# Carrying the scan state across chunks: the state buffer, its carry path and the semaphores around them

A Trainium2 kernel in raw Bass, reviewed for correctness before it was run.

## The reference

~~~python
import numpy as np
import jax
import jax.numpy as jnp
def _softmax(x, axis=-1):
    return jax.nn.softmax(x, axis=axis)
def _gelu(x):
    return jax.nn.gelu(x, approximate=True)
def _silu(x):
    return jax.nn.silu(x)
def _sigmoid(x):
    return jax.nn.sigmoid(x)
def _layernorm(x, axis=-1, eps=1e-05):
    m = jnp.mean(x, axis=axis, keepdims=True)
    v = jnp.var(x, axis=axis, keepdims=True)
    return (x - m) / jnp.sqrt(v + eps)
def _scatter_add(tgt, idx, src, axis=0):
    return tgt.at[idx].add(src)
def _segment_sum(src, seg, n):
    return jax.ops.segment_sum(src, seg, n)
kernel_name = 'mk_seq_postln_d1_jaxref_r4_5884d6'
def setup_inputs(seed: int=0):
    np.random.seed(seed)
    _w = jnp.asarray
    def _L0_attn_setup():
        import jax, jax.numpy as jnp
        import numpy as np
        D_MODEL = 256
        N_STATE = 16
        D_INNER = 2 * D_MODEL
        DT_RANK = (D_MODEL + 15) // 16
        K_CONV = 4
        B, L = (1, 256)
        def _causal_dw_conv(x, w, b):
            K = w.shape[1]
            xp = jnp.pad(x, ((0, 0), (K - 1, 0), (0, 0)))
            Lx = x.shape[1]
            out = b
            for k in range(K):
                out = out + xp[:, k:k + Lx, :] * w[:, k]
            return out
        def _selective_scan(u, delta, A, Bm, Cm, D):
            dA = jnp.exp(delta[..., None] * A)
            dBu = delta[..., None] * Bm[:, :, None, :] * u[..., None]
            dA_t = jnp.moveaxis(dA, 1, 0)
            dBu_t = jnp.moveaxis(dBu, 1, 0)
            C_t = jnp.moveaxis(Cm, 1, 0)
            def step(h, inp):
                dA_i, dBu_i, C_i = inp
                h = dA_i * h + dBu_i
                y = jnp.einsum('bdn,bn->bd', h, C_i)
                return (h, y)
            h0 = jnp.zeros(u.shape[:1] + A.shape, dtype=u.dtype)
            _, ys = jax.lax.scan(step, h0, (dA_t, dBu_t, C_t))
            y = jnp.moveaxis(ys, 0, 1)
            return y + u * D
        key = jax.random.key(seed)
        ks = jax.random.split(key, 9)
        s = lambda fan_in: 1.0 / np.sqrt(fan_in)
        x = jax.random.normal(ks[0], (B, L, D_MODEL), dtype=jnp.float32)
        W_in = jax.random.normal(ks[1], (D_MODEL, 2 * D_INNER), dtype=jnp.float32) * s(D_MODEL)
        conv_w = jax.random.normal(ks[2], (D_INNER, K_CONV), dtype=jnp.float32) * s(K_CONV)
        conv_b = jnp.zeros((D_INNER,), dtype=jnp.float32)
        W_x = jax.random.normal(ks[3], (D_INNER, DT_RANK + 2 * N_STATE), dtype=jnp.float32) * s(D_INNER)
        W_dt = jax.random.normal(ks[4], (DT_RANK, D_INNER), dtype=jnp.float32) * s(DT_RANK)
        b_dt = jax.random.normal(ks[5], (D_INNER,), dtype=jnp.float32) * 0.01
        A_log = jnp.log(jnp.broadcast_to(jnp.arange(1, N_STATE + 1, dtype=jnp.float32), (D_INNER, N_STATE)))
        D = jnp.ones((D_INNER,), dtype=jnp.float32)
        W_out = jax.random.normal(ks[6], (D_INNER, D_MODEL), dtype=jnp.float32) * s(D_INNER)
        return {'x': x, 'W_in': W_in, 'conv_w': conv_w, 'conv_b': conv_b, 'W_x': W_x, 'W_dt': W_dt, 'b_dt': b_dt, 'A_log': A_log, 'D': D, 'W_out': W_out}
    _L0_attn_in = _L0_attn_setup()
    def _L0_ffn_setup():
        import jax, jax.numpy as jnp
        import numpy as np
        DIM = 256
        HIDDEN = 768
        SCALE = 1.0 / 127.0
        def _dequant(w_int, dtype):
            return w_int.astype(dtype) * jnp.asarray(SCALE, dtype)
        key = jax.random.key(seed)
        k_x, k_g, k_u, k_d = jax.random.split(key, 4)
        x = jax.random.normal(k_x, (4, 512, DIM), dtype=jnp.float32)
        w_gate = jax.random.randint(k_g, (HIDDEN, DIM), -127, 128, dtype=jnp.int32)
        w_up = jax.random.randint(k_u, (HIDDEN, DIM), -127, 128, dtype=jnp.int32)
        w_down = jax.random.randint(k_d, (DIM, HIDDEN), -127, 128, dtype=jnp.int32)
        return {'x': x, 'w_gate': w_gate, 'w_up': w_up, 'w_down': w_down}
    _L0_ffn_in = _L0_ffn_setup()
    _d = {'L0_attn_x': _L0_attn_in['x'], 'L0_attn_W_in': _L0_attn_in['W_in'], 'L0_attn_conv_w': _L0_attn_in['conv_w'], 'L0_attn_conv_b': _L0_attn_in['conv_b'], 'L0_attn_W_x': _L0_attn_in['W_x'], 'L0_attn_W_dt': _L0_attn_in['W_dt'], 'L0_attn_b_dt': _L0_attn_in['b_dt'], 'L0_attn_A_log': _L0_attn_in['A_log'], 'L0_attn_D': _L0_attn_in['D'], 'L0_attn_W_out': _L0_attn_in['W_out'], 'L0_ffn_w_gate': _L0_ffn_in['w_gate'], 'L0_ffn_w_up': _L0_ffn_in['w_up'], 'L0_ffn_w_down': _L0_ffn_in['w_down']}
    _x0 = _d['L0_attn_x']
    _d['L0_attn_x'] = jax.random.normal(jax.random.fold_in(jax.random.key(seed), 1), (4, 2048, 256), dtype=_x0.dtype)
    del _x0
    return _d
def reference(L0_attn_x, L0_attn_W_in, L0_attn_conv_w, L0_attn_conv_b, L0_attn_W_x, L0_attn_W_dt, L0_attn_b_dt, L0_attn_A_log, L0_attn_D, L0_attn_W_out, L0_ffn_w_gate, L0_ffn_w_up, L0_ffn_w_down):
    def _L0_attn_ref(x, W_in, conv_w, conv_b, W_x, W_dt, b_dt, A_log, D, W_out):
        import jax, jax.numpy as jnp
        import numpy as np
        D_MODEL = 256
        N_STATE = 16
        D_INNER = 2 * D_MODEL
        DT_RANK = (D_MODEL + 15) // 16
        K_CONV = 4
        B, L = (1, 256)
        def _causal_dw_conv(x, w, b):
            K = w.shape[1]
            xp = jnp.pad(x, ((0, 0), (K - 1, 0), (0, 0)))
            Lx = x.shape[1]
            out = b
            for k in range(K):
                out = out + xp[:, k:k + Lx, :] * w[:, k]
            return out
        def _selective_scan(u, delta, A, Bm, Cm, D):
            dA = jnp.exp(delta[..., None] * A)
            dBu = delta[..., None] * Bm[:, :, None, :] * u[..., None]
            dA_t = jnp.moveaxis(dA, 1, 0)
            dBu_t = jnp.moveaxis(dBu, 1, 0)
            C_t = jnp.moveaxis(Cm, 1, 0)
            def step(h, inp):
                dA_i, dBu_i, C_i = inp
                h = dA_i * h + dBu_i
                y = jnp.einsum('bdn,bn->bd', h, C_i)
                return (h, y)
            h0 = jnp.zeros(u.shape[:1] + A.shape, dtype=u.dtype)
            _, ys = jax.lax.scan(step, h0, (dA_t, dBu_t, C_t))
            y = jnp.moveaxis(ys, 0, 1)
            return y + u * D
        silu = jax.nn.silu
        x_and_res = x @ W_in
        x_in, res = jnp.split(x_and_res, 2, axis=-1)
        x_conv = silu(_causal_dw_conv(x_in, conv_w, conv_b))
        x_dbl = x_conv @ W_x
        dt, Bm, Cm = jnp.split(x_dbl, [DT_RANK, DT_RANK + N_STATE], axis=-1)
        delta = jax.nn.softplus(dt @ W_dt + b_dt)
        A = -jnp.exp(A_log)
        y = _selective_scan(x_conv, delta, A, Bm, Cm, D)
        return y * silu(res) @ W_out
    def _L0_ffn_ref(x, w_gate, w_up, w_down):
        import jax, jax.numpy as jnp
        import numpy as np
        DIM = 256
        HIDDEN = 768
        SCALE = 1.0 / 127.0
        def _dequant(w_int, dtype):
            return w_int.astype(dtype) * jnp.asarray(SCALE, dtype)
        wg = _dequant(w_gate, x.dtype)
        wu = _dequant(w_up, x.dtype)
        wd = _dequant(w_down, x.dtype)
        gate = jnp.einsum('bsd,hd->bsh', x, wg)
        up = jnp.einsum('bsd,hd->bsh', x, wu)
        h = jax.nn.silu(gate) * up
        return jnp.einsum('bsh,dh->bsd', h, wd)
    x = L0_attn_x
    x = _layernorm(x + _L0_attn_ref(x, L0_attn_W_in, L0_attn_conv_w, L0_attn_conv_b, L0_attn_W_x, L0_attn_W_dt, L0_attn_b_dt, L0_attn_A_log, L0_attn_D, L0_attn_W_out), axis=-1)
    x = _layernorm(x + _L0_ffn_ref(x, L0_ffn_w_gate, L0_ffn_w_up, L0_ffn_w_down), axis=-1)
    return x
_drawn_inputs = setup_inputs
def setup_inputs(seed=0):
    import zlib
    import numpy as np
    out = dict(_drawn_inputs(seed))
    spreads = {'L0_attn_conv_b': (0.0, 0.1), 'L0_attn_D': (1.0, 0.2)}
    factors = {'L0_attn_b_dt': 8.0}
    for name, (base, spread) in spreads.items():
        noise = np.random.default_rng([zlib.crc32(name.encode()), seed]).standard_normal(out[name].shape)
        drawn = base * np.exp(spread * noise) if base else spread * noise
        out[name] = jnp.asarray(drawn.astype(out[name].dtype))
    for name, factor in factors.items():
        out[name] = (out[name] * factor).astype(out[name].dtype)
    return out
~~~

## The kernel before

This version passed the check below.

Parts that the change does not touch are left out, as marked.

~~~python
from contextlib import ExitStack
import numpy as np
import concourse.bass as bass
from concourse import mybir
F32 = mybir.dt.float32
F32R = mybir.dt.float32r
F16 = mybir.dt.float16
I32 = mybir.dt.int32
ALU = mybir.AluOpType
ACT = mybir.ActivationFunctionType
P = 128
T = 512
TT = T // P
KCONV = 4
HALO = KCONV - 1
LN_EPS = 1e-5
W_SCALE = 1.0 / 127.0
EXP_SET = "natural_log_exp_and_others"
SILU_SET = "silu_and_others"
FILL_AT = {"xin2": (2, 2), "xin3": (5, 7), "yt0": (6,), "yt1": (9,), "conv0": (10,), "o0": (10, 10, 13, 13),
           "o1": (13, 13, 14, 14), "conv1": (14,), "o2": (17, 17, 17, 18), "o3": (18, 18, 18, 18), "conv2": (19,),
           "res0": (20, 20), "res1": (23, 24), "x1t0": (26,), "conv3": (26,), "x1t1": (28,), "res2": (31, 31),
# ... lines 23 to 28 left out
FILLS = list(FILL_AT)
FRONT = ("xin", "conv", "res", "dtb", "ct", "dt")
BANK = {"xin2": 1, "xin3": 0, "yt0": 1, "yt1": 1, "conv0": 0, "o0": 1, "o1": 0, "conv1": 1, "o2": 1, "o3": 0,
# ... lines 32 to 35 left out
F_FILLS = sorted((name for name in FILLS if name.rstrip("0123456789") in FRONT), key=lambda name: FILL_AT[name][-1])
K_FILLS = sorted((name for name in FILLS if name not in F_FILLS), key=lambda name: FILL_AT[name][-1])
NK = len(K_FILLS)
K_AT = {name: n for n, name in enumerate(K_FILLS)}
FILL_BANKS = 2
EARLY_FILL = {"xin0": (0, 0), "xin1": (1, 3), "xin2": (5, 5), "xin3": (7, 7), "conv0": (4,), "conv1": (8,),
              "conv2": (14,), "conv3": (21,)}
EARLY_READ = {"xin0": 1, "xin1": 4, "xin2": 8, "xin3": 9, "conv0": 5.5, "conv1": 10, "conv2": 15, "conv3": 23}
UPPER = LOWER = 2
TURN_AT, WEIGH_AT, ADD_AT, BACK_AT = (4, 4, 6, 7), (5, 7), (5, 7), (7, 9)
GT = 4
READ_AT = {"xin0": -6.5, "conv0": 13.5, "res0": 25, "xin1": 2, "conv1": 16, "res1": 26, "xin2": 4.5, "conv2": 23,
# ... lines 48 to 52 left out
BEAT = {"soft exp": [48.5, 51, 56.5, 56.5], "soft ln": [49, 51.5, 57, 59.5], "add u": [52, 55, 60, 63],
# ... lines 54 to 57 left out
FIRST_FILLS = ["xin0", "xin1", "xin2", "xin3", "conv2", "conv0", "conv1", "conv3", "dtb", "dt0", "dt1", "ct", "dt2", "dt3"]
FIRST_RES = ["o0", "o1", "o2", "o3"]
FIRST_CONVS = [2, 0, 1, 3]
DIAGONAL = FIRST_CONVS[0]
WARM = 20
CAST_AT, WEIGHT_PARTS = 13, 9
FIRST_AT = {name: n for n, name in enumerate(FIRST_FILLS)}
FIRST_BANKS = FILL_BANKS + 4
assert sorted(FIRST_FILLS + ["res0", "res1", "res2", "res3"]) == sorted(F_FILLS)
STORE_AT = max(int(BEAT["norm"][1][-1]) + 1 - 64, 0)
AHEAD = 2
DBU = 4
HOLD = (0, 3)
SILUS = sorted(int(BEAT[name][0]) for name in ("silu uz", "silu gate"))
assert all(start <= BEAT[name][1] <= int(start) + AHEAD + 0.5 for name in ("silu uz", "silu gate") for start in BEAT[name][:1])
assert not [at for kind in ("soft exp", "soft ln", "rstd") for at in BEAT[kind] for start, end in (BEAT["silu uz"], BEAT["silu gate"])
            if start < at % 64 <= end]
SAVE_AT = 3
assert all(b - a > AHEAD + 1 for a, b in zip(SILUS, SILUS[1:]))
assert all(len(at) == TT and at[-1] <= BEAT["rstd"][n] for n, at in enumerate(BEAT["square"]))
AFTER_SILU = [start + AHEAD + 1 for start in SILUS]
HELD = {start + 1 + HOLD[n]: start + AHEAD for n, start in enumerate(SILUS) if HOLD[n]}
assert all(last < product < 64 and product - last <= DBU for product, last in HELD.items())
SLOTS = (0, 0.5)
def due(names, beat):
    return [name for name in names if READ_AT[name] == beat]
def fill_at(c, name):
# ... lines 85 to 91 left out
def state_due(at, i, beat):
    n, off = divmod(beat - at, 4)
    if off:
        return None
    return (i, n) if n >= 0 else (i - 1, n + 16)
def in_steps(at, beat, first, last):
    return not (first if beat < at else last)
def rows_due(kind, which, beat):
# ... lines 100 to 102 left out
def mamba_swiglu(nc, x, x_t, w_in, conv_w, conv_b, w_x, w_dt, b_dt, a_log, d_skip, w_out, w_gate_t, w_up_t,
                 w_down_t, out):
    rows, DM = x.shape
    DI = w_out.shape[0]
    NS = a_log.shape[1]
    R = w_dt.shape[0]
    HID = w_down_t.shape[0]
    SEQ = 2048
    NCH = rows // T
    PER_SEQ = SEQ // T
    KK, DB, HB = DM // P, DI // P, HID // P
    NH = NS * DB
    NUP, NLOW = NS * UPPER, NS * LOWER
    NSUM = (NS - 1) * LOWER
    HALF = UPPER * P
    DP = DB // 2
    PIECE = 2
    NB = NS // PIECE
    assert conv_w.shape == (P, DI // (P // KCONV))
    assert PER_SEQ == 4
    assert DB == TT == UPPER + LOWER == 4 and KK == 2 and HB == 6 and NS == 16 and R == 16
    XB, XC = 32, 64
    XD = P
    GROUP = P // KCONV
    GROUPS = P // GROUP
    x_flat = x.rearrange("r d -> (r d)")
    out_flat = out.rearrange("r d -> (r d)")
    xt_v = x_t.rearrange("(k p) s -> p k s", p=P)
    b_rows = nc.dram_tensor("b_rows", [2, NS, T], F32, kind="Internal").ap()
    with ExitStack() as ctx:
        def sb(name, shape, dt=F32):
            return ctx.enter_context(nc.sbuf_tensor(name, shape, dt))
        def bank(name):
            return ctx.enter_context(nc.psum_tensor(name, [P, T], F32))
        def sem(name):
            return ctx.enter_context(nc.semaphore(name))
# ... lines 139 to 147 left out
        ones_row, eps_s = consts[:, 2 * DB:2 * DB + 1], consts[:, 2 * DB + 1:2 * DB + 2]
        a_s = sb("a_s", [P, DB, NS])
        diag_d = sb("diag_d", [P, DB, P])
        taps = sb("taps", [P, DB, GROUPS, GROUP])
        ident = sb("ident", [P, P])
        xt_s = sb("xt_s", [P, KK, T])
        xin = sb("xin", [P, DB, HALO + T + HALO])
        xs = sb("xs", [P, GROUPS, T])
        u = sb("u", [P, 2, DB, T])
        z = sb("z", [P, 2, DB, T])
        delta = sb("delta", [P, 2, DB, T])
        du = sb("du", [P, 2, DB, T])
        xd = sb("xd", [XD, T])
        ct = sb("ct", [P, 2, TT, NS])
        brep = sb("brep", [P, 2, PIECE, T])
        dbu = sb("dbu", [P, DBU, T])
        da_ahead = sb("da_ahead", [P, AHEAD, T])
        h = sb("h", [P, 2, DB, T + 1])
        carry = sb("carry", [P, NS, DB])
        acc = sb("acc", [P, 2, LOWER, DI])
        gt = sb("gt", [P, GT, DI])
        eye = gt[:, 0, 0:GROUP]
        convw_s = gt[:, 1, 0:DB * GROUPS].rearrange("p (m g) -> p m g", m=DB)
        direct_w = gt[:, 3, 0:KCONV]
        direct_d = gt[:, 2, :].rearrange("p (k d) -> p k d", k=KCONV)
        kb = sb("kb", [P, HB, T])
        xr = sb("xr", [P, 2, TT, DM])
        x1t = sb("x1t", [P, 2, KK, T], F32R)
        stats = sb("stats", [P, 10, TT])
        row_sum = stats[:, 0:2, :]
        neg_mean, sq, rstd, nmr = [stats[:, n:n + 2, :] for n in range(2, 10, 2)]
        da = [bank(f"da{n}") for n in range(2)]
        ht_upper, ht_lower = bank("ht_upper"), bank("ht_lower")
        y_upper = [bank(f"y_upper{n}") for n in range(2)]
        fill_banks = [bank(f"fill{n}") for n in range(FILL_BANKS)]
        win_loaded, res_loaded = sem("win_loaded"), sem("res_loaded")
        conv_loaded, w_loaded = sem("conv_loaded"), sem("w_loaded")
        small_loaded = sem("small_loaded")
        ones_set, wdt_zero = sem("ones_set"), sem("wdt_zero")
        ident_zero, ident_ready, tiles_set = sem("ident_zero"), sem("ident_ready"), sem("tiles_set")
        taps_ready, a_exp, a_ready, w_ready = sem("taps_ready"), sem("a_exp"), sem("a_ready"), sem("w_ready")
        da_ready, dbu_ready, h_ready = sem("da_ready"), sem("dbu_ready"), sem("h_ready")
        upper_turned, lower_turned = sem("upper_turned"), sem("lower_turned")
        gt_ready, gt_back, upper_done = sem("gt_ready"), sem("gt_back"), sem("upper_done")
        acc_begun, acc_done = sem("acc_begun"), sem("acc_done")
        carry_saved, zeros_set = sem("carry_saved"), sem("zeros_set")
        first_loaded = [sem(f"first_loaded{m}") for m in range(DB)]
        direct_loaded, direct_ready = sem("direct_loaded"), sem("direct_ready")
        eye_ready, xs_loaded = sem("eye_ready"), sem("xs_loaded")
        xt_loaded, xin_ready = sem("xt_loaded"), sem("xin_ready")
        xin_filled, conv_filled, res_filled, dt_filled = [sem(f"{name}_filled") for name in ("xin", "conv", "res", "dt")]
        res_raw, conv_raw, u_ready, z_ready = sem("res_raw"), sem("conv_raw"), sem("u_ready"), sem("z_ready")
        first_res_ready, first_res_raw = sem("first_res_ready"), sem("first_res_raw")
        first_b_ready, rows_set = sem("first_b_ready"), sem("rows_set")
        xd_ready, ct_ready, dt_abs = sem("xd_ready"), sem("ct_ready"), sem("dt_abs")
# ... lines 203 to 229 left out
        def tap_rows(c, m, rows):
            if isinstance(c, int) and c == 0 and m:
                return h[rows, m // 2, :, 0:T]
            return xs[rows, :, :]
        def after(eng, semaphore, value):
            if not isinstance(value, int) or value > 0:
                eng.wait_ge(semaphore, value)
# ... lines 237 to 248 left out
        def ahead(beat):
            for start in SILUS:
                if start < beat <= start + AHEAD:
                    return beat - start - 1
            return None
        spare = da + fill_banks + [ht_upper, ht_lower] + y_upper
        DA0, DA1, FILL0, FILL1, HT0, HT1, TURN, YF = range(8)
        TAIL = {"y2": DA0, "y3": DA1, "o0": FILL1, "o1": HT0, "o2": HT1, "x0": YF, "o3": TURN,
# ... lines 257 to 259 left out
        LAST, LPAR = NCH - 1, (NCH - 1) % 2
        HALFT = T // 2
        NPAIR = HB // 2
        def tail_bank(name):
            return spare[TAIL[name]]
        def wait_tail(eng, name):
            eng.wait_ge(tail_filled, list(TAIL).index(name) + 1)
        def tile(t):
            return slice(t * P, (t + 1) * P)
        def half_of(t):
            return slice(t * HALFT, (t + 1) * HALFT)
        def tail_high(t):
            return h[:, 0, t, HALFT:T].bitcast(F16).rearrange("p (k t) -> p k t", k=KK)
        def steps(step):
            for i in range(NCH):
                step(i, i % 2)
        @block.sync
        def _(sp):
            def load_xt(c):
                sp.dma_start(xt_place(c), xt_v[:, :, bass.ds(c * T, T)]).then_inc(xt_loaded, 16)
            def tokens(flat, start):
# ... lines 281 to 294 left out
            def write_b(c):
                for half in range(2):
                    after(sp, b_loaded[half], 8 * NB * (c - 1))
                after(sp, xd_ready, 2 * c + 2)
                sp.dma_start(b_rows[c % 2, :, :], xd[XB:XB + NS, :]).then_inc(b_written, 16)
            def spread_b(c, p, later=0):
                if p == 0:
# ... lines 302 to 316 left out
            sp.dma_start(wx_s[:, :, 0:R], w_x_v[:, :, 0:R]).then_inc(small_loaded, 16)
            sp.dma_start(wx_s[:, :, XB:XB + NS], w_x_v[:, :, R:R + NS]).then_inc(small_loaded, 16)
            sp.dma_start(wx_s[:, :, XC:XC + NS], w_x_v[:, :, R + NS:R + 2 * NS]).then_inc(small_loaded, 16)
            sp.wait_ge(wdt_zero, 1)
            sp.dma_start(wdt_s[0:R, :], w_dt).then_inc(small_loaded, 16)
# ... lines 322 to 381 left out
        def _(pe):
# ... lines 383 to 405 left out
            def wait_bank(c, name):
                if (c, name) in held_before and held_before[c, name]:
                    pe.wait_ge(*taken(*held_before[c, name]))
                elif (c, name) in held_before:
                    wait_first([n for n in FIRST_FILLS if front_bank(0, n) is front_bank(c, name)][-1])
                elif FIRST_AT[name] >= FIRST_BANKS:
                    wait_first(FIRST_FILLS[FIRST_AT[name] - FIRST_BANKS])
# ... lines 413 to 467 left out
            def turn_sum(c, name, par, pair):
# ... lines 469 to 477 left out
                mm.then_inc(kp_ready, 1)
            def turn_onto(dst, block, last):
                return nc.tensor.matmul(dst, lhsT=block, rhs=ident[:, :], is_transpose=True, start=False, stop=last,
                                        skip_group_check=True)
            def skip(bank, par, m, times, begins):
                nc.tensor.matmul(bank[:, m % 2 * HALF:(m % 2 + 1) * HALF], diag_d[:, m, :], u[:, par, m, times],
                                 start=begins, stop=False, skip_group_check=True)
            def out_proj(c, name, t, m):
                pe.wait_ge(upper_done if t < UPPER else lower_done, c * DP + m // 2 + 1)
                if m == 0:
                    wait_bank(c, name)
# ... lines 489 to 560 left out
                    if name in F_FILLS:
                        for c, now in fronts(i, beat, NCH):
                            for part, at in enumerate(fill_at(c, name)):
                                if at == now:
                                    fill_front(c, name, part)
                    elif i > 0:
                        for part, at in enumerate(FILL_AT[name]):
                            if at == beat:
                                fill_back(i - 1, name, part)
            def turn(bank, n, t):
                for m in range(DB):
                    mm = nc.tensor.transpose(bank[:, m * P:(m + 1) * P], h[:, n % 2, m, t * P:(t + 1) * P], ident[:, :])
                return mm
            def turn_upper(i, n, k):
                pe.wait_ge(h_ready, i * NH + (n + 1) * DB)
                after(pe, gt_ready, i * NUP + n * UPPER + k)
                turn(ht_upper, n, k).then_inc(upper_turned, 1)
            def turn_lower(i, n, k):
                pe.wait_ge(h_ready, i * NH + (n + 1) * DB)
                before = n * LOWER + k - 1
                if 0 <= before < LOWER:
                    pe.wait_ge(acc_begun, i * LOWER + before + 1)
                else:
                    after(pe, acc_done, i * NSUM + max(before - LOWER + 1, 0))
                turn(ht_lower, n, UPPER + k).then_inc(lower_turned, 1)
            def turn_back(i, par, n, k):
                if n == 0 and k == 0:
                    after(pe, upper_copied, i * DP)
                pe.wait_ge(gt_ready, i * NUP + n * UPPER + k + 1)
                for m in range(DB):
                    mm = nc.tensor.matmul(y_upper[m // 2][:, (m % 2) * HALF + k * P:(m % 2) * HALF + (k + 1) * P],
                                          lhsT=gt[:, (n * UPPER + k) % GT, m * P:(m + 1) * P], rhs=ident[:, :],
                                          is_transpose=True, start=(n == 0 and k == 0 and m % 2 == 0),
                                          stop=(n == NS - 1 and k == UPPER - 1 and m % 2 == 1),
                                          skip_group_check=True)
                mm.then_inc(gt_back, 1)
                if k == 0 and 0 < n <= DB:
                    skip(y_upper[(n - 1) // 2], par, n - 1, slice(0, HALF), False)
            def turns(i, par, beat, first, last):
                for j, at in enumerate(TURN_AT + BACK_AT):
                    due_now = state_due(at, i, beat)
                    if due_now is None or not in_steps(at, beat, first, last):
                        continue
                    c, n = due_now
# ... lines 605 to 610 left out
            def first_b(n):
                nc.tensor.matmul(da[n][:, :], row_of_b(n), xd[:, :],
                                 start=True, stop=True).then_inc(first_b_ready, 1)
            pe.wait_ge(ident_ready, 1)
            for n in range(WARM):
                nc.tensor.transpose(da[1][:, n % TT * P:(n % TT + 1) * P], ident[:, :], ident[:, :])
            pe.wait_ge(win_loaded, 16)
            for m in range(DB):
                for k in range(KK):
                    in_proj(0, f"xin{m}", m, k)
            pe.wait_ge(taps_ready, DB * GROUPS)
            pe.wait_ge(rows_set, PIECE)
            pe.wait_ge(small_loaded, 16 * 7)
            pe.wait_ge(tiles_set, 5)
            pe.wait_ge(diag_ready, DB)
            direct_conv()
            conv(0, "conv0", 0)
            dt_b(0, 0, 0)
            conv(0, "conv1", 1)
            dt_b(0, 0, 1)
            conv(0, "conv3", 3)
            dt_b(0, 0, 2)
            dt_b(0, 0, 3)
# ... lines 634 to 643 left out
            def step(i, par):
                first, last = [isinstance(i, int) and i == c for c in (0, NCH - 1)]
                if isinstance(i, int) and i == 1:
                    pe.wait_ge(w_loaded, 16 * 4)
# ... lines 648 to 656 left out
            for beat in range(NH):
                if state_due(BACK_AT[1], NCH, beat) == (LAST, NS - 1):
                    pe.wait_ge(h_ready, NCH * NH)
                    for k in range(LOWER):
                        tail_skip(f"y{UPPER + k}", k)
# ... lines 662 to 690 left out
            def tail_down(name, t):
# ... lines 692 to 695 left out
                mm.then_inc(tail_filled, 1)
            pe.wait_ge(h_ready, NCH * NH)
            pe.wait_ge(res2_done, NCH * TT)
            for name in TAIL:
# ... lines 700 to 724 left out
        def _(act):
# ... lines 726 to 871 left out
            def weigh(i, par, n, k):
                if n == 0:
                    act.wait_ge(ct_ready, i + 1)
                act.wait_ge(upper_turned, i * NUP + n * UPPER + k + 1)
                after(act, gt_back, i * NUP + n * UPPER + k + 1 - GT)
                nc.scalar.activation(gt[:, (n * UPPER + k) % GT, :], ht_upper[:, :], ACT.Copy, scale=ct[:, par, k, n:n + 1])\
                    .then_inc(gt_ready, 1)
            def begin_sum(i, par, k):
                act.wait_ge(ct_ready, i + 1)
                act.wait_ge(lower_turned, i * NLOW + k + 1)
                nc.scalar.activation(acc[:, par, k, :], ht_lower[:, :], ACT.Copy, scale=ct[:, par, UPPER + k, 0:1])\
                    .then_inc(acc_begun, 1)
            def sums(i, par, beat, first, last):
                for k in range(2):
                    due_now = state_due(WEIGH_AT[k], i, beat)
                    if due_now is not None and in_steps(WEIGH_AT[k], beat, first, last):
                        c, n = due_now
                        weigh(c, par if beat >= WEIGH_AT[k] else 1 - par, n, k)
                    if beat == ADD_AT[k] and not last:
                        begin_sum(i, par, k)
            for g in range(GROUPS):
                act.dma_start(direct_w[slice(g, P, GROUPS), :],
                              conv_w.rearrange("(j k) n -> n j k", k=KCONV)[DIAGONAL * GROUPS + g],
                              allow_slow_non_contiguous=True).then_inc(direct_loaded, 16)
            nc.scalar.preload_act_table_set(SILU_SET)
            act.wait_ge(conv_loaded, 32)
            act.wait_ge(tiles_set, 5)
            copy(xin[:, :, 0:HALO], xin[:, :, T:T + HALO]).then_inc(xin_ready, 1)
            read_front(0, 0, ["xin0"])
            for m in FIRST_CONVS[1:]:
                act.wait_ge(xin_ready, m + 2)
                for k in range(1, KCONV, 2):
                    act.dma_start(tap_rows(0, m, slice(k, P, KCONV)), xin[:, m, k:k + T]).then_inc(first_loaded[m], 16)
            for m in FIRST_CONVS:
                act.wait_ge(*filled(0, f"conv{m}"))
                nc.scalar.activation(u[:, 0, m, :], front_bank(0, f"conv{m}")[:, :], ACT.Silu,
# ... lines 908 to 918 left out
            def between(i, par, at):
                first, last = i == 0, i == NCH - 1
                if i >= 2:
                    norms(i - 2, par, NH + at)
# ... lines 923 to 980 left out
        def _(pool):
            nc.gpsimd.memset(ident[:, :], 0.0).then_inc(ident_zero, 1)
            pool.wait_ge(ident_zero, 1)
            nc.gpsimd.affine_select(out=ident[:, :], in_=ident[:, :], compare_op=ALU.not_equal, fill=1.0, base=0,
                                    pattern=[[-1, P]], channel_multiplier=1).then_inc(ident_ready, 1)
            pool.wait_ge(ident_ready, 1)
            pool.wait_ge(small_loaded, 16 * 7)
            for m in range(DB):
                nc.gpsimd.tensor_scalar(diag_d[:, m, :], ident[:, :], d_s[:, m:m + 1], None, ALU.mult).then_inc(diag_ready, 1)
            def times_b(i, par, beat):
                n, m = beat // DB, beat % DB
                if n == 0:
                    pool.wait_ge(du_ready, i * DB + m + 1)
                if n % PIECE == 0 and m == 0:
                    piece = n // PIECE
                    pool.wait_ge(b_loaded[piece % 2], 8 * NB * i + 16 * (piece // 2 + 1))
                used = beat - DBU if beat >= DBU else max(b for b in range(NH) if b % DBU == beat) - NH
                after(pool, h_ready, i * NH + max(used, HELD.get(beat, used)) + 1)
                nc.gpsimd.tensor_tensor(dbu[:, beat % DBU, :], du[:, par, m, :],
                                        brep[:, n // PIECE % 2, n % PIECE, :], ALU.mult).then_inc(dbu_ready, 1)
            def cast(n, k):
                if n == 0 and k == 0:
                    pool.wait_ge(w_loaded, 16 * 4)
                if n < 2:
                    third = slice(k * (HID // 3), (k + 1) * (HID // 3))
# ... lines 1006 to 1011 left out
            def shift(c, which):
                pool.wait_ge(mean_ready[which], c + 1)
                pool.wait_ge(rstd_step[which], 2 * (c + 1))
                nc.gpsimd.tensor_tensor(nmr[:, which, :], neg_mean[:, which, :], rstd[:, which, :], ALU.mult)\
                    .then_inc(nmr_ready[which], 1)
            def normalise(c, par, which, t):
                pool.wait_ge(nmr_ready[which], c + 1)
                nc.gpsimd.tensor_scalar(xr[:, par, t, :], xr[:, par, t, :], rstd[:, which, t:t + 1],
                                        nmr[:, which, t:t + 1], ALU.mult, ALU.add)\
                    .then_inc((x1_ready, o_ready)[which], 1)
            def positive_part(c, par, m):
                pool.wait_ge(relu_ready, (c - 1) * DB + m + 1)
                pool.wait_ge(dt_ln, c * DB + m + 1)
                nc.gpsimd.tensor_tensor(delta[:, par, m, :], delta[:, par, m, :], du[:, par, m, :], ALU.add)\
                    .then_inc(delta_ready, 1)
            def times_u(c, par, m):
                pool.wait_ge(u_ready, c)
                pool.wait_ge(delta_ready, c * DB + m + 1)
                nc.gpsimd.tensor_tensor(du[:, par, m, :], delta[:, par, m, :], u[:, par, m, :], ALU.mult)\
                    .then_inc(du_ready, 1)
            def times_z(c, par, k):
                if k < DP:
                    pool.wait_ge(z_ready, c + 1)
                    pool.wait_ge(upper_copied, c * DP + k + 1)
                else:
                    pool.wait_ge(lower_copied, c * DP + k - DP + 1)
                blocks, times = slice(k % DP * 2, k % DP * 2 + 2), slice(0, HALF) if k < DP else slice(HALF, T)
                nc.gpsimd.tensor_tensor(kb[:, blocks, times], kb[:, blocks, times], z[:, par, blocks, times], ALU.mult)\
                    .then_inc(upper_done if k < DP else lower_done, 1)
            def save_carry(i, n, ends):
                start = T - 1 + ends
                nc.gpsimd.tensor_copy(carry[:, n, :], h[:, n % 2, :, start])\
                    .then_inc(carry_saved, 1)
            def step(i, par):
                first, last = [isinstance(i, int) and i == c for c in (0, NCH - 1)]
                ends, ended = [int(c % PER_SEQ == PER_SEQ - 1) for c in (i, i - 1)]
                for beat in range(NH):
                    times_b(i, par, beat)
                    if first and CAST_AT <= beat < CAST_AT + 2 * WEIGHT_PARTS and (beat - CAST_AT) % 2 == 0:
                        cast(*divmod((beat - CAST_AT) // 2, 3))
                    n = beat // DB - 1
                    if beat % DB == SAVE_AT and n >= 0:
                        save_carry(i, n, ends)
                    elif beat == SAVE_AT and not first:
                        save_carry(i - 1, NS - 1, ended)
                    for which in [] if first else tiles_due("shift", beat):
                        shift(i - 1, which)
                    for which in [] if isinstance(i, int) and i < 2 else tiles_due("shift", NH + beat):
                        shift(i - 2, which)
                    for which in range(2):
                        for t in [] if first else rows_due("norm", which, beat):
                            normalise(i - 1, 1 - par, which, t)
                        for t in [] if isinstance(i, int) and i < 2 else rows_due("norm", which, NH + beat):
                            normalise(i - 2, par, which, t)
                    for k in [] if first else tiles_due("times z", beat):
                        times_z(i - 1, 1 - par, k)
                    for m in [] if last else tiles_due("add u", beat):
                        positive_part(i + 1, 1 - par, m)
                    for m in [] if last else tiles_due("times u", beat):
                        times_u(i + 1, 1 - par, m)
            nc.gpsimd.memset(h[:, :, :, T:T + 1], 0.0).then_inc(zeros_set, 1)
            pool.wait_ge(zeros_set, 1)
            steps(step)
            for beat in range(NH):
                for which in tiles_due("shift", NH + beat):
                    shift(NCH - 2, which)
                for which in range(2):
                    for t in rows_due("norm", which, NH + beat):
                        normalise(NCH - 2, NCH % 2, which, t)
        @block.vector
        def _(dve):
            def residual(c, par, name, which):
                n, t = K_AT[name], int(name[-1])
                dve.wait_ge(kp_ready, c * NK + n + 1)
                nc.vector.scalar_tensor_tensor(out=xr[:, par, t, :], in0=fill_bank(name)[:, 0:DM], scalar=1.0,
                                               in1=xr[:, par, t, :], op0=ALU.mult, op1=ALU.add,
                                               accum_out=row_sum[:, which, t:t + 1])\
                    .then_inc((res1_done, res2_done)[which], 1)
# ... lines 1090 to 1138 left out
            def tail_norm(which, t):
                dve.wait_ge(mean_ready[which], LAST + t + 1)
                dve.wait_ge(rstd_step[which], 2 * (LAST + t + 1))
                nc.vector.tensor_scalar(xr[:, LPAR, t, :], xr[:, LPAR, t, :], neg_mean[:, which, t:t + 1],
                                        rstd[:, which, t:t + 1], ALU.add, ALU.mult)\
                    .then_inc((x1_ready, o_ready)[which], 1)
            def tail_low(half):
# ... lines 1146 to 1149 left out
            def tail_hid(half, pair):
# ... lines 1151 to 1154 left out
                nc.vector.scalar_tensor_tensor(out=hid, in0=tail_bank(name).rearrange("p (n t) -> p n t", n=2),
                                               scalar=W_SCALE, in1=hid, op0=ALU.mult, op1=ALU.mult)\
                    .then_inc(hid_ready, 1)
            def scan(i, beat):
                n, m = beat // DB, beat % DB
                slot = ahead(beat)
                dve.wait_ge(da_ready, i * NH + beat + 1)
                dve.wait_ge(dbu_ready, i * NH + beat + 1)
                after(dve, lower_turned, i * NLOW + (n - 1) * LOWER)
                after(dve, carry_saved, i * NS + n - 1)
                nc.vector.tensor_tensor_scan(h[:, n % 2, m, 0:T], da[beat % 2][:, :] if slot is None
                                             else da_ahead[:, slot, :], dbu[:, beat % DBU, :],
                                             carry[:, n, m:m + 1], ALU.mult, ALU.add).then_inc(h_ready, 1)
            def sum_states(i, par, n, k):
                if n == 0:
                    return
                dve.wait_ge(lower_turned, i * NLOW + n * LOWER + k + 1)
                if n == 1:
                    dve.wait_ge(acc_begun, i * LOWER + k + 1)
                else:
                    dve.wait_ge(acc_done, i * NSUM + (n - 2) * LOWER + k + 1)
                nc.vector.scalar_tensor_tensor(out=acc[:, par, k, :], in0=ht_lower[:, :],
                                               scalar=ct[:, par, UPPER + k, n:n + 1], in1=acc[:, par, k, :],
                                               op0=ALU.mult, op1=ALU.add).then_inc(acc_done, 1)
            def sums(i, par, beat, first, last):
                for k in range(2):
                    due_now = state_due(ADD_AT[k], i, beat)
                    if due_now is not None and in_steps(ADD_AT[k], beat, first, last):
                        c, n = due_now
                        sum_states(c, par if beat >= ADD_AT[k] else 1 - par, n, k)
            nc.vector.memset(wdt_s[:, :], 0.0).then_inc(wdt_zero, 1)
            nc.vector.memset(carry[:, :, :], 0.0).then_inc(tiles_set, 1)
            nc.vector.memset(xin[:, :, T:T + 2 * HALO], 0.0).then_inc(tiles_set, 1)
            nc.vector.memset(wx_s[:, :, R:XB], 0.0).then_inc(tiles_set, 1)
            nc.vector.memset(wx_s[:, :, XB + NS:XC], 0.0)
            nc.vector.memset(wx_s[:, :, XC + NS:XD], 0.0).then_inc(tiles_set, 1)
            nc.vector.memset(ones_row[:, :], 0.0).then_inc(ones_set, 1)
            dve.wait_ge(ones_set, 1)
            nc.vector.memset(ones_row[0:XB, :], 1.0).then_inc(ones_set, 1)
            dve.wait_ge(ones_set, 2)
            nc.vector.memset(ones_row[0:R, :], 0.0).then_inc(ones_set, 1)
            dve.wait_ge(ones_set, 3)
            nc.vector.memset(eps_s[:, :], LN_EPS).then_inc(tiles_set, 1)
            nc.vector.memset(row_sum[:, :, :], 0.0).then_inc(res2_done, TT)
            dve.wait_ge(res2_done, TT)
            dve.wait_ge(tiles_set, 5)
            dve.wait_ge(ident_ready, 1)
            dve.wait_ge(conv_loaded, 32)
            nc.vector.tensor_reduce(eye[:, :], ident[:, :].rearrange("p (j k) -> p j k", k=KCONV), mybir.AxisListType.X,
                                    ALU.add).then_inc(eye_ready, 1)
            dve.wait_ge(eye_ready, 1)
            for m in range(DB):
                for g in range(GROUPS):
                    nc.vector.tensor_scalar(taps[:, m, g, :], eye[:, :], convw_s[:, m, g:g + 1], None, ALU.mult)\
                        .then_inc(taps_ready, 1)
            def first_xin(m):
# ... lines 1211 to 1216 left out
            for k in range(KCONV):
                nc.vector.tensor_scalar(direct_d[:, k, :].rearrange("p (g j) -> p g j", g=GROUPS),
                                        ident[:, :].rearrange("p (j g) -> p g j", g=GROUPS),
                                        direct_w[:, k:k + 1], None, ALU.mult).then_inc(direct_ready, 1)
            first_xin(2)
            first_xin(3)
            for n in range(PIECE):
                nc.vector.tensor_copy(row_of_b(n), ident[:, XB + n:XB + n + 1].broadcast_to([P, P])).then_inc(rows_set, 1)
            def first_u(m):
                d = delta[:, 0, m, :]
                dve.wait_ge(dt_ln, m + 1)
                nc.vector.scalar_tensor_tensor(out=d, in0=front_bank(0, f"dt{m}")[:, :], scalar=0.0, in1=d,
                                               op0=ALU.max, op1=ALU.add).then_inc(delta_ready, 1)
                dve.wait_ge(delta_ready, m + 1)
                dve.wait_ge(conv_raw, FIRST_CONVS.index(m) + 1)
                nc.vector.tensor_tensor(du[:, 0, m, :], d, u[:, 0, m, :], ALU.mult).then_inc(du_ready, 1)
            dve.wait_ge(a_exp, 1)
            nc.vector.tensor_scalar(a_s[:, :, :], a_s[:, :, :], -1.0, None, ALU.mult).then_inc(a_ready, 1)
            for n in range(PIECE):
                dve.wait_ge(first_b_ready, n + 1)
                nc.vector.tensor_copy(brep[:, 0, n, :], da[n][:, :]).then_inc(b_loaded[0], 8)
                if n == 0:
                    first_u(0)
# ... lines 1240 to 1287 left out
def kernel(L0_attn_x, L0_attn_W_in, L0_attn_conv_w, L0_attn_conv_b, L0_attn_W_x, L0_attn_W_dt, L0_attn_b_dt,
# ... lines 1289 to 1306 left out
    args = [nc.dram_tensor(name, a.shape, mb.dt.from_np(a.dtype), kind="ExternalInput").ap()
            for name, a in arrays.items()]
    out = nc.dram_tensor("out", rows.shape, mb.dt.from_np(rows.dtype), kind="ExternalOutput").ap()
# ... lines 1310 to 1313 left out
~~~

## The change

The selective scan needs each state's last value from one 512-token chunk as the initial value in the next. The earlier version had GpSimd copy those end columns into a `carry` tile. This version widens `h` by 30 columns and starts each scan one column lower than the previous scan in the same slot, so every end column survives until the next chunk reads it as the scan's initial operand. A sequence's first chunk starts from the immediate 0.0, which removes `carry`, the zero column, the GpSimd copies and two semaphores.

~~~diff
--- before.py
+++ after.py
@@ -71,9 +71,8 @@
 SILUS = sorted(int(BEAT[name][0]) for name in ("silu uz", "silu gate"))
 assert all(start <= BEAT[name][1] <= int(start) + AHEAD + 0.5 for name in ("silu uz", "silu gate") for start in BEAT[name][:1])
 assert not [at for kind in ("soft exp", "soft ln", "rstd") for at in BEAT[kind] for start, end in (BEAT["silu uz"], BEAT["silu gate"])
             if start < at % 64 <= end]
-SAVE_AT = 3
 assert all(b - a > AHEAD + 1 for a, b in zip(SILUS, SILUS[1:]))
 assert all(len(at) == TT and at[-1] <= BEAT["rstd"][n] for n, at in enumerate(BEAT["square"]))
 AFTER_SILU = [start + AHEAD + 1 for start in SILUS]
 HELD = {start + 1 + HOLD[n]: start + AHEAD for n, start in enumerate(SILUS) if HOLD[n]}
@@ -117,8 +116,9 @@
     HALF = UPPER * P
     DP = DB // 2
     PIECE = 2
     NB = NS // PIECE
+    SLIDE = PER_SEQ * NS // 2 - 1
     assert conv_w.shape == (P, DI // (P // KCONV))
     assert PER_SEQ == 4
     assert DB == TT == UPPER + LOWER == 4 and KK == 2 and HB == 6 and NS == 16 and R == 16
     XB, XC = 32, 64
@@ -161,10 +161,9 @@
         ct = sb("ct", [P, 2, TT, NS])
         brep = sb("brep", [P, 2, PIECE, T])
         dbu = sb("dbu", [P, DBU, T])
         da_ahead = sb("da_ahead", [P, AHEAD, T])
-        h = sb("h", [P, 2, DB, T + 1])
-        carry = sb("carry", [P, NS, DB])
+        h = sb("h", [P, 2, DB, T + SLIDE])
         acc = sb("acc", [P, 2, LOWER, DI])
         gt = sb("gt", [P, GT, DI])
         eye = gt[:, 0, 0:GROUP]
         convw_s = gt[:, 1, 0:DB * GROUPS].rearrange("p (m g) -> p m g", m=DB)
@@ -189,9 +188,8 @@
         da_ready, dbu_ready, h_ready = sem("da_ready"), sem("dbu_ready"), sem("h_ready")
         upper_turned, lower_turned = sem("upper_turned"), sem("lower_turned")
         gt_ready, gt_back, upper_done = sem("gt_ready"), sem("gt_back"), sem("upper_done")
         acc_begun, acc_done = sem("acc_begun"), sem("acc_done")
-        carry_saved, zeros_set = sem("carry_saved"), sem("zeros_set")
         first_loaded = [sem(f"first_loaded{m}") for m in range(DB)]
         direct_loaded, direct_ready = sem("direct_loaded"), sem("direct_ready")
         eye_ready, xs_loaded = sem("eye_ready"), sem("xs_loaded")
         xt_loaded, xin_ready = sem("xt_loaded"), sem("xin_ready")
@@ -267,8 +265,14 @@
         def tile(t):
             return slice(t * P, (t + 1) * P)
         def half_of(t):
             return slice(t * HALFT, (t + 1) * HALFT)
+        def h_at(c, n):
+            return SLIDE - (c % PER_SEQ * (NS // 2) + n // 2)
+        def h_times(c, n, m, first, last):
+            return h[:, n % 2, m, h_at(c, n) + first:h_at(c, n) + last]
+        def h_end(c, n, m):
+            return h_times(c, n, m, T - 1, T)
         def tail_high(t):
             return h[:, 0, t, HALFT:T].bitcast(F16).rearrange("p (k t) -> p k t", k=KK)
         def steps(step):
             for i in range(NCH):
@@ -566,24 +570,24 @@
                     elif i > 0:
                         for part, at in enumerate(FILL_AT[name]):
                             if at == beat:
                                 fill_back(i - 1, name, part)
-            def turn(bank, n, t):
+            def turn(bank, i, n, t):
                 for m in range(DB):
-                    mm = nc.tensor.transpose(bank[:, m * P:(m + 1) * P], h[:, n % 2, m, t * P:(t + 1) * P], ident[:, :])
+                    mm = nc.tensor.transpose(bank[:, m * P:(m + 1) * P], h_times(i, n, m, t * P, (t + 1) * P), ident[:, :])
                 return mm
             def turn_upper(i, n, k):
                 pe.wait_ge(h_ready, i * NH + (n + 1) * DB)
                 after(pe, gt_ready, i * NUP + n * UPPER + k)
-                turn(ht_upper, n, k).then_inc(upper_turned, 1)
+                turn(ht_upper, i, n, k).then_inc(upper_turned, 1)
             def turn_lower(i, n, k):
                 pe.wait_ge(h_ready, i * NH + (n + 1) * DB)
                 before = n * LOWER + k - 1
                 if 0 <= before < LOWER:
                     pe.wait_ge(acc_begun, i * LOWER + before + 1)
                 else:
                     after(pe, acc_done, i * NSUM + max(before - LOWER + 1, 0))
-                turn(ht_lower, n, UPPER + k).then_inc(lower_turned, 1)
+                turn(ht_lower, i, n, UPPER + k).then_inc(lower_turned, 1)
             def turn_back(i, par, n, k):
                 if n == 0 and k == 0:
                     after(pe, upper_copied, i * DP)
                 pe.wait_ge(gt_ready, i * NUP + n * UPPER + k + 1)
@@ -620,9 +624,9 @@
                     in_proj(0, f"xin{m}", m, k)
             pe.wait_ge(taps_ready, DB * GROUPS)
             pe.wait_ge(rows_set, PIECE)
             pe.wait_ge(small_loaded, 16 * 7)
-            pe.wait_ge(tiles_set, 5)
+            pe.wait_ge(tiles_set, 4)
             pe.wait_ge(diag_ready, DB)
             direct_conv()
             conv(0, "conv0", 0)
             dt_b(0, 0, 0)
@@ -894,9 +898,9 @@
                               conv_w.rearrange("(j k) n -> n j k", k=KCONV)[DIAGONAL * GROUPS + g],
                               allow_slow_non_contiguous=True).then_inc(direct_loaded, 16)
             nc.scalar.preload_act_table_set(SILU_SET)
             act.wait_ge(conv_loaded, 32)
-            act.wait_ge(tiles_set, 5)
+            act.wait_ge(tiles_set, 4)
             copy(xin[:, :, 0:HALO], xin[:, :, T:T + HALO]).then_inc(xin_ready, 1)
             read_front(0, 0, ["xin0"])
             for m in FIRST_CONVS[1:]:
                 act.wait_ge(xin_ready, m + 2)
@@ -1037,24 +1041,14 @@
                     pool.wait_ge(lower_copied, c * DP + k - DP + 1)
                 blocks, times = slice(k % DP * 2, k % DP * 2 + 2), slice(0, HALF) if k < DP else slice(HALF, T)
                 nc.gpsimd.tensor_tensor(kb[:, blocks, times], kb[:, blocks, times], z[:, par, blocks, times], ALU.mult)\
                     .then_inc(upper_done if k < DP else lower_done, 1)
-            def save_carry(i, n, ends):
-                start = T - 1 + ends
-                nc.gpsimd.tensor_copy(carry[:, n, :], h[:, n % 2, :, start])\
-                    .then_inc(carry_saved, 1)
             def step(i, par):
                 first, last = [isinstance(i, int) and i == c for c in (0, NCH - 1)]
-                ends, ended = [int(c % PER_SEQ == PER_SEQ - 1) for c in (i, i - 1)]
                 for beat in range(NH):
                     times_b(i, par, beat)
                     if first and CAST_AT <= beat < CAST_AT + 2 * WEIGHT_PARTS and (beat - CAST_AT) % 2 == 0:
                         cast(*divmod((beat - CAST_AT) // 2, 3))
-                    n = beat // DB - 1
-                    if beat % DB == SAVE_AT and n >= 0:
-                        save_carry(i, n, ends)
-                    elif beat == SAVE_AT and not first:
-                        save_carry(i - 1, NS - 1, ended)
                     for which in [] if first else tiles_due("shift", beat):
                         shift(i - 1, which)
                     for which in [] if isinstance(i, int) and i < 2 else tiles_due("shift", NH + beat):
                         shift(i - 2, which)
@@ -1068,10 +1062,8 @@
                     for m in [] if last else tiles_due("add u", beat):
                         positive_part(i + 1, 1 - par, m)
                     for m in [] if last else tiles_due("times u", beat):
                         times_u(i + 1, 1 - par, m)
-            nc.gpsimd.memset(h[:, :, :, T:T + 1], 0.0).then_inc(zeros_set, 1)
-            pool.wait_ge(zeros_set, 1)
             steps(step)
             for beat in range(NH):
                 for which in tiles_due("shift", NH + beat):
                     shift(NCH - 2, which)
@@ -1160,12 +1152,15 @@
                 slot = ahead(beat)
                 dve.wait_ge(da_ready, i * NH + beat + 1)
                 dve.wait_ge(dbu_ready, i * NH + beat + 1)
                 after(dve, lower_turned, i * NLOW + (n - 1) * LOWER)
-                after(dve, carry_saved, i * NS + n - 1)
-                nc.vector.tensor_tensor_scan(h[:, n % 2, m, 0:T], da[beat % 2][:, :] if slot is None
+                begins = i % PER_SEQ == 0
+                if not begins:
+                    dve.wait_ge(h_ready, (i - 1) * NH + beat + 1)
+                nc.vector.tensor_tensor_scan(h_times(i, n, m, 0, T), da[beat % 2][:, :] if slot is None
                                              else da_ahead[:, slot, :], dbu[:, beat % DBU, :],
-                                             carry[:, n, m:m + 1], ALU.mult, ALU.add).then_inc(h_ready, 1)
+                                             0.0 if begins else h_end(i - 1, n, m),
+                                             ALU.mult, ALU.add).then_inc(h_ready, 1)
             def sum_states(i, par, n, k):
                 if n == 0:
                     return
                 dve.wait_ge(lower_turned, i * NLOW + n * LOWER + k + 1)
@@ -1182,9 +1177,8 @@
                     if due_now is not None and in_steps(ADD_AT[k], beat, first, last):
                         c, n = due_now
                         sum_states(c, par if beat >= ADD_AT[k] else 1 - par, n, k)
             nc.vector.memset(wdt_s[:, :], 0.0).then_inc(wdt_zero, 1)
-            nc.vector.memset(carry[:, :, :], 0.0).then_inc(tiles_set, 1)
             nc.vector.memset(xin[:, :, T:T + 2 * HALO], 0.0).then_inc(tiles_set, 1)
             nc.vector.memset(wx_s[:, :, R:XB], 0.0).then_inc(tiles_set, 1)
             nc.vector.memset(wx_s[:, :, XB + NS:XC], 0.0)
             nc.vector.memset(wx_s[:, :, XC + NS:XD], 0.0).then_inc(tiles_set, 1)
@@ -1196,9 +1190,9 @@
             dve.wait_ge(ones_set, 3)
             nc.vector.memset(eps_s[:, :], LN_EPS).then_inc(tiles_set, 1)
             nc.vector.memset(row_sum[:, :, :], 0.0).then_inc(res2_done, TT)
             dve.wait_ge(res2_done, TT)
-            dve.wait_ge(tiles_set, 5)
+            dve.wait_ge(tiles_set, 4)
             dve.wait_ge(ident_ready, 1)
             dve.wait_ge(conv_loaded, 32)
             nc.vector.tensor_reduce(eye[:, :], ident[:, :].rearrange("p (j k) -> p j k", k=KCONV), mybir.AxisListType.X,
                                     ALU.add).then_inc(eye_ready, 1)
~~~

## The check

The check is the build for the chip, then a run in the instruction-level simulator with its race detector on. The run must end, and the outputs must be finite and agree with the reference within bounds. The ways it can end:

A. it passes
B. a data race: two accesses to the same memory (SBUF, PSUM or DRAM) that nothing orders, a PSUM bank conflict among them
C. a semaphore race: a wait that different increments can meet, or an increment or clear that is not ordered with a wait and can change what the wait sees
D. deadlock or hang: instructions wait on each other for ever, whether the build finds the cycle, the simulator stops, or the run times out
E. NaN or inf turns up in an output or on the way
F. wrong values: finite, but they differ from the reference by more than the check allows
G. a read of memory that was never written or still holds another tile's data, or an access out of bounds
H. the build refuses the kernel: no space, an operand or instruction that the hardware rules do not allow, or a check of the builder such as low-precision accumulation
I. the chip stops the program with an error

## The review, before the run

**Window arithmetic.** `SLIDE = PER_SEQ * NS // 2 - 1` is 31, and `h_at` gives 31 − q with q = 8·(c % 4) + n//2. The value q runs 0..31 in each parity slot.
- The highest column touched is 31 + 511 = 542, and `h` has 543 columns. The lowest start is 0.
- State (c−1, n) with start s ends at column s + 511. The next write in that slot covers s−1 to s+510, and later writes go lower still.
- Scan (c, n) writes s−8 to s+503 and reads s+511. The end is intact and does not overlap the output.

**Restart at `i % PER_SEQ == 0`.** The start returns to 31 and overwrites the old ends.
- Ends of a sequence's last chunk are never read, since `begins` selects 0.0.
- Ends of its third chunk were read by the scans of its last chunk. Before scan (i, 0), DVE waits `lower_turned` for `i * NLOW - LOWER`, so PE has turned state 14 of the previous chunk. `turn_lower` itself waits `h_ready` for all scans through that state.
- For n = 1 the wait is `i * NLOW`, which covers state 15. Both slots are closed.

**RAW on DVE.** The initial value is now a pointer scalar that DVE wrote 64 scans earlier. The Trainium skill's VectorE page says program order does not make a same-engine read-after-write safe. The code waits with `dve.wait_ge(h_ready, (i - 1) * NH + beat + 1)`, which names exactly that scan's increment. Only scans increment `h_ready`, in order, so this wait is unambiguous and cannot block.

**PE readers.** `turn` reads `h_times(i, n, m, t * P, (t + 1) * P)`, the same window that the scan wrote. The pair `(c, n)` from `state_due` carries the previous chunk's index for late turns, including c = 15 in the tail; `in_steps` prevents c = −1. Overwriting is held by the unchanged `lower_turned` wait. Both upper turns of a state precede its last lower turn on PE.

**Other users of `h`.**
- `tap_rows` uses columns 0:T as scratch for chunk 0. The first scans still overlap that area behind the same conv, u, du and dbu chain as before. Columns 512–542 have no earlier user.
- `tail_high` uses `h[:, 0, t, HALFT:T]`. Chunk 15, state 14 has q = 31 and start 0, so its window is 0:512 as in the old layout. The nearest end read then is column 519, outside that scratch.

**Removed orderings.** Scans lose the `carry_saved` wait, but `dbu_ready` for the current beat already puts DVE behind later GpSimd work. The copy was the only visible reader of the zero column. No new cross-engine wait exists, so no new cycle can form.

**Counts.** `tiles_set` now has four increments: xin, two on wx_s, and eps. The three visible waits went from 5 to 4. A leftover 5 in an omitted line would hang; none is visible.

**Values.** The old code put 0 into `carry` after chunk 3 of each sequence and at the start. The new one uses 0.0 at i = 0, 4, 8, 12. These are equivalent, and the state remains fp32.

**Operands.** The initial is a [P, 1] fp32 slice or an immediate. All SBUF inputs start at partition 0. Odd column starts are legal for fp32, because the skill's SBUF page only asks for element alignment.

**Uninitialised reads.** Every transposed window is exactly a scanned window, and every end read was written.

**Space: the least trusted place.** `h` grows by 960 bytes per partition and `carry` frees 256, a net 704. The visible tiles sum to about 176.6 KB. The omitted weights, estimated from their shapes (w_in 8192, wx 2048, wdt 2048, w_out 4096, three FFN weights of 6144), plus constants bring the total near 211.5 KB. The skill's SBUF page leaves about 208 KiB, or about 212,800 bytes, so roughly 1.3 KB remains. This is tight, and it depends on omitted allocations.

Chances: A 87%, B 3%, C 1%, D 2%, E 0.5%, F 2%, G 1%, H 3%, I 0.5%.

Forecast: A.

## The result

The version passed the check. It also gave the right result on a Trainium2 chip.

## Which parts matter

Each of these was run through the same check:

- the change without its part at lines 570 to 585 (from `def turn(bank, n, t):`) of the kernel before: gave wrong values ("output 0 (4, 2048, 256): relative error 6.683e-01 (under 2e-2 is asked for); farthest at (3, 1894, 126): -2.46966290473938 for 3.296503782272339")
- the change without its part at lines 624 to 898 (from `pe.wait_ge(tiles_set, 5)`) of the kernel before: deadlocked ("DeadlockException: Deadlock detected! / simulate(): machine quiescent with 11 timeline(s) still parked — deadlock: /   core 0 I-13771: parked on SemWait { wait: SyncWait { sync_type: semaphore, id: 109, ant_name: Some("tiles_set"), wait_mode: sem_ge_imm, wait_value: Some(5), wait_reg: None }, receive_overhead_ns: 8 }")

## Why

**The sliding windows.** `h_at` gives 31 − q, where q is `c % PER_SEQ * (NS // 2) + n // 2` and runs 0..31 in each parity slot. The last column touched is 31 + 511 = 542, and `h` has `T + SLIDE` = 543 columns.

Take slot 0 at the start of a chunk c that does not begin a sequence, with s the start of state 0 in chunk c−1. The eight ends still needed lie at s + 511 down to s + 504. The scan of state 0 writes s − 8 to s + 503, so it clears the lowest live end by one column. Each later state in the slot writes one column lower, and its own end stays above all later writes until the start goes back to 31. Without the chunk term in `h_at`, the scan would write over its own initial value and over ends still to be read (not run).

**The readers must move with the windows.** PE now transposes `h_times(i, n, m, t * P, (t + 1) * P)`. The run that kept the fixed columns gave relative error 6.683e-01. Its farthest element, (3, 1894, 126), is flat row 8038, in chunk 15. There the window starts at 7 − n//2, so a read from column 0 is up to seven tokens off. The values stayed finite. That fits columns 0:T having been written by the chunk-0 tap scratch, but the run does not prove it.

**Initial value on DVE.** The scalar `h_end(i - 1, n, m)` was written by DVE itself one chunk earlier. `dve.wait_ge(h_ready, (i - 1) * NH + beat + 1)` names that scan's increment. The same order also follows from `dbu_ready`: `times_b` waits on `h_ready` for a later scan before it writes its slot. Whether the check passes without the explicit wait is not run.

**Return to the high start.** At chunks 4, 8 and 12 the start goes back to 31. `after(dve, lower_turned, i * NLOW + (n - 1) * LOWER)` makes state 0 wait for the turns of state 14 in the previous chunk, and state 1 for those of state 15. These are the last users of slots 0 and 1. `turn_lower` itself waits for all scans of its state, so their reads of old ends are finished too. The old ends are not needed, because `0.0 if begins` starts the new sequence. Chunk numbers are Python integers, since `steps` loops over `range(NCH)`, so the choice is made at build time.

**Tap scratch.** Some of chunk 0's conv taps share `h` with the first scans. In the reference, both delta and B come from `x_conv @ W_x`, which sums over all four blocks. Any `dbu` product therefore follows all four convolutions.

**Counts.** Four increments of `tiles_set` remain: `xin`, two on `wx_s`, and `eps_s`. In code order, the `wait_ge` on PE stands before `direct_conv()`, that on ACT before the copy into `xin`, and the holder would be a fifth DVE memset, which the change removed. The run that kept the 5 in that part deadlocked on `tiles_set` with `wait_value: Some(5)`. The message does not say which engine owned the instruction it names.

**Space.** `h` grows by 960 bytes per partition and `carry` gave back 256. The build accepted the net 704 bytes. The remaining margin is not shown.

## On a chip

A simulator pass alone leaves open whether a scalar that DVE wrote is visible to a later DVE instruction on silicon; here the code's `h_ready` wait covers it, and the version also gave the right result on a Trainium2 chip. Nothing shown tells how many chip runs were made.

## The review in hindsight

The forecast of A was right. Two steps decided it. The first was the window arithmetic: "The next write in that slot covers s−1 to s+510, and later writes go lower still" covers every live end, not only the one being read. The second was the restart argument, which matched the `lower_turned` waits to states 14 and 15, the last users of the two slots.

The count of four `tiles_set` increments was also correct. Its remark that a leftover 5 "would hang" is what the second run with a part left out showed. The point that PE must read "the same window that the scan wrote" is what the first such run showed.

The place named as least trusted, space, turned out to hold. That estimate depended on allocations left out above, and the review said so. The tap-scratch line named the conv, u, du and dbu chain without saying why one block's product waits for all four convolutions; the contraction over `W_x` is the missing step, and the conclusion stands.

## What to carry to other kernels

When a buffer's window starts to move from use to use, list the columns still to be read at each write, and the last user before the window returns to its first place. Every reader must take the same offset as the writer; here one reader left on fixed columns gave finite but wrong values. When an instruction that increments a semaphore is removed, recount every absolute wait on that semaphore and lower those whose count included the removed increment; here waits left at the old count deadlocked.
